# A change to a kernel

A Trainium2 kernel in raw Bass. Each change is traced through the code before it is run; then its result is given, and at the end why.

## The inputs

From the reference program:

~~~python
kernel_name = 'mk_audio_tower_d1_tok_audfeat256_r4_bad35e'
~~~

The reference program's inputs, by name, type and shape:

~~~text
x: float32 [64, 4, 256]
L0_tok_W1: float32 [64, 4]
L0_tok_b1: float32 [64]
L0_tok_W2: float32 [64, 64]
L0_tok_b2: float32 [64]
L0_tok_W3: float32 [64, 4]
L0_tok_b3: float32 [64]
L0_tok_W4: float32 [64, 64]
L0_tok_b4: float32 [64]
L0_attn_Wq: float32 [64, 64]
L0_attn_bq: float32 [64]
L0_attn_Wk: float32 [64, 64]
L0_attn_bk: float32 [64]
L0_attn_Wv: float32 [64, 64]
L0_attn_bv: float32 [64]
L0_attn_Wg: float32 [64, 192]
L0_attn_bg: float32 [192]
L0_attn_input_bias: float32 [64]
L0_attn_norm_scale: float32 [64]
L0_ffn_Wr: float32 [64, 8]
L0_ffn_br: float32 [8]
L0_ffn_W1: float32 [8, 64, 64]
L0_ffn_b1: float32 [8, 64]
L0_ffn_g1: float32 [8, 64]
L0_ffn_be1: float32 [8, 64]
L0_ffn_m1: float32 [8, 64]
L0_ffn_v1: float32 [8, 64]
L0_ffn_W2: float32 [8, 64, 64]
L0_ffn_b2: float32 [8, 64]
L0_ffn_g2: float32 [8, 64]
L0_ffn_be2: float32 [8, 64]
L0_ffn_m2: float32 [8, 64]
L0_ffn_v2: float32 [8, 64]
L0_ffn_Wo: float32 [8, 64, 64]
L0_ffn_bo: float32 [8, 64]
~~~

## The kernel

This version passes the check below. Parts that the changes do not touch are left out, as marked.

~~~python
from contextlib import ExitStack
import concourse.bass as bass
from concourse import mybir
F32 = mybir.dt.float32
ALU = mybir.AluOpType
ACT = mybir.ActivationFunctionType
AX_X = mybir.AxisListType.X
P = 128
D = 64
T = 256
NB = 64
GB = 8
SB = GB // 2
G = NB // GB
PC = SB * T
HC = PC // 2
# ... lines 17 to 23 stand in the diff
NFC = NB // 2 * T // FC
TOK_EPS, RMS_EPS, BN_EPS = 1e-5, 1e-8, 1e-3
# ... lines 26 to 32 stand in the diff
    with ExitStack() as ctx:
        def sb(name, shape):
            return ctx.enter_context(nc.sbuf_tensor(name, shape, F32))
        def sem(name):
            return ctx.enter_context(nc.semaphore(name))
        ident = sb("ident", [P, P])
        mean_mat = sb("mean_mat", [P, P])
# ... lines 40 to 60 left out
        decay_ends = sb("decay_ends", [P, G * GB])
        X = sb("X", [4, GB * T])
        A = sb("A", [P, GB * T])
        CT = sb("CT", [P, PC])
        Z = sb("Z", [P, GB * T])
        U = sb("U", [P, GB * UW])
        UF = sb("UF", [P, GB * UW])
        SQ = sb("SQ", [P, PC])
        XC_IS = sb("XC_IS", [P, PC])
        RS_FS = sb("RS_FS", [P, PC])
        LF_UT = sb("LF_UT", [P, PC])
        LI = sb("LI", [P, PC])
        K_NN = sb("K_NN", [P, PC])
# ... lines 74 to 76 left out
        EO = sb("EO", [P, PC])
        M = sb("M", [P, SB * UW])
        NC_ = sb("NC_", [P, PC])
        HR = sb("HR", [P, PC])
        AT = sb("AT", [P, GB, 3 * C])
        ends = sb("ends", [P, GB])
        lam = sb("lam", [P, GB])
        SQL = sb("SQL", [P, PC])
        RSL = sb("RSL", [P, PC])
        zeros = sb("zeros", [P, C])
        side = sb("side", [P, 2])
        rows = SQL[0:NV, 0:P]
        bn_rows = SQL[0:NBN, P:2 * P]
        w2_raw = RSL[:, 0:P]
        w4_raw = RSL[0:D, P:2 * P]
        H1 = [A[:, 0:1024].rearrange("p (s c) -> p s c", s=2), A[:, 1024:2048].rearrange("p (s c) -> p s c", s=2)]
        H2 = [Z[:, 0:1024].rearrange("p (s c) -> p s c", s=2), Z[:, 1024:2048].rearrange("p (s c) -> p s c", s=2)]
        WM = AT[:, 0:4, 0:T]
        BOW = LF_UT[:, 0:T]
        wb = K_NN[:, :].rearrange("p (t c) -> p t c", t=2)
# ... lines 97 to 103 left out
        TB = [ctx.enter_context(nc.psum_tensor(f"TB{j}", [P, 512], F32)) for j in range(4)]
        QB = [ctx.enter_context(nc.psum_tensor(f"QB{j}", [P, 512], F32)) for j in range(4)]
# ... lines 106 to 108 left out
        Z3 = Z[:, :].rearrange("p (n c) -> p n c", c=T)
# ... lines 110 to 113 left out
        def hs(h):
            return slice(HC * h, HC * h + HC)
# ... lines 116 to 119 left out
        def hh(a, h):
            return HH[:, bass.ds(a * PC + HC * h, HC)]
        def xn2(a, h):
            return XN2[:, bass.ds(a * PC + HC * h, HC)]
        def col(name):
            i = ROWS.index(name)
            return cols[:, i:i + 1]
        def bn_cols(name):
            i = NV + BN_ROWS.index(name) * EP
            return cols[:, i:i + EP]
        neg_bf, bias_i, neg_bo, a_bias, c_bias, out_scale = (col2[:, i:i + 1] for i in range(6))
# ... lines 131 to 148 left out
        s = {n: sem(n) for n in (
            "ac_mm", "a_out", "c_out", "mix_relu", "mix_mm", "mix_add", "uf_out", "fin_mm", "fin_add", "h1_out",
            "lnc_mm", "sq_out", "xc_out", "var_mm", "rs_ln", "rs_out", "xn_out",
            "proj_mm", "f_out", "i_out", "k_out", "q_out", "v_out", "o_out", "kz_out",
            "f_abs", "f_exp", "f_log", "lf_out", "li_out", "m_out", "t1_out", "lf2_out", "lg_out",
            "o_abs", "o_exp", "o_log", "sp_out", "ee_out", "et_out",
            "fs_out", "is_out", "nc_out", "ends_out", "nd_out", "ar_out", "eu_out", "u_out", "lam_in", "lam_out",
            "ends_kept", "ik_out", "nn_out", "nq_out", "den_mm", "den_sq", "den_out",
            "at_mm", "at_out", "ut_mm", "ut_out", "av_mm", "tmp_out", "hr_a", "hr_out", "o_h",
            "sqo_out", "rms_mm", "rms_add", "rr_ln", "rr_out", "y_out", "h2_out",
            "l2c_mm", "sq2_out", "xc2_out", "var2_mm", "rs2_ln", "rs2_out", "xn2_out", "feat_out")}
# ... lines 160 to 163 left out
        def after(engine, semaphore, count):
            if not isinstance(count, int) or count > 0:
                engine.wait_ge(semaphore, count)
# ... lines 167 to 169 left out
        def _(sp):
            def load_x(g):
                return sp.dma_start(X[:, :].rearrange("d (b l) -> d b l", l=T),
                                    x[bass.ds(g * GB, GB)].rearrange("b d l -> d b l"))
# ... lines 174 to 181 left out
            for n, v in (("tok_b1", tok_b1), ("tok_b2", tok_b2), ("tok_b3", tok_b3), ("tok_b4", tok_b4), ("bq", bq),
                         ("bk", bk), ("bv", bv), ("bgi", bg[0:D]), ("bgf", bg[D:2 * D]), ("bgo", bg[2 * D:3 * D]),
                         ("input_bias", input_bias), ("norm_scale", norm_scale)):
                i = ROWS.index(n)
# ... lines 186 to 188 left out
            with sp.Fori(1, G) as g:
                sp.wait_ge(s["ac_mm"], 4 * g)
                load_x(g).then_inc(x_in, 16)
            ov = out.rearrange("(g s f n) (p r) d -> g s f p n (r d)", g=G, s=2, f=2, n=2, r=2)
            with sp.Fori(0, G) as g:
# ... lines 194 to 198 left out
            for f in range(2):
                sp.wait_ge(stored[f], 16 * 2 * G)
        @block.gpsimd
        def _(pool):
# ... lines 203 to 223 left out
            for i, v in enumerate((b1, g1, be1, m1, v1, b2, g2, be2, m2, v2)):
# ... lines 225 to 238 left out
            def turn(it, att, late):
                a, l = it - 1, it - 2
                if late:
                    for h in range(2):
                        pool.wait_ge(s["rr_out"], 2 * l + h + 1)
                        nc.gpsimd.tensor_tensor(RSL[:, hs(h)], HR[:, hs(h)], RSL[:, hs(h)], ALU.mult)\
                            .then_inc(s["y_out"], 1)
                if att:
                    pool.wait_ge(s["k_out"], 2 * a + 2)
                    pool.wait_ge(s["at_mm"], GB * a)
                    for k in range(2):
                        nc.gpsimd.tensor_tensor(KZ[:, k, :], K_NN[:, :], side[:, k:k + 1].to_broadcast([P, PC]),
                                                ALU.mult).then_inc(s["kz_out"], 1)
                    pool.wait_ge(s["m_out"], SB * a + SB)
                    nc.gpsimd.tensor_tensor(rowsof(LF_UT[:, :]), rowsof(LF_UT[:, :]), M3[:, :, 0:T], ALU.add)\
                        .then_inc(s["t1_out"], 1)
                    pool.wait_ge(s["t1_out"], a + 1)
                    nc.gpsimd.tensor_tensor(rowsof(LF_UT[:, :]), rowsof(LF_UT[:, :]), M3[:, :, 1:UW], ALU.subtract)\
# ... lines 257 to 261 left out
                    nc.gpsimd.tensor_tensor(LI[:, :], LI[:, :], NC_[:, :], ALU.add).then_inc(s["ar_out"], 1)
                    nc.gpsimd.tensor_tensor(XC_IS[:, :], XC_IS[:, :], K_NN[:, :], ALU.mult).then_inc(s["ik_out"], 1)
                    for h in range(2):
                        pool.wait_ge(s["eu_out"], a + 1)
                        pool.wait_ge(s["v_out"], 2 * a + h + 1)
                        nc.gpsimd.tensor_tensor(V[:, hs(h)], V[:, hs(h)], LI[:, hs(h)], ALU.mult)\
                            .then_inc(s["u_out"], 1)
                    for h in range(2):
                        pool.wait_ge(s["nn_out"], SB * a + 2 * h + 2)
                        nc.gpsimd.tensor_tensor(K_NN[:, hs(h)], K_NN[:, hs(h)], Q[:, hs(h)], ALU.mult)\
                            .then_inc(s["nq_out"], 1)
                    pool.wait_ge(s["sp_out"], a + 1)
                    nc.gpsimd.tensor_tensor(EO[:, :], EO[:, :], NC_[:, :], ALU.add).then_inc(s["ee_out"], 1)
                if late:
                    for n in range(SB):
                        pool.wait_ge(s["xn2_out"], 2 * l + n // 2 + 1)
                        pool.wait_ge(s["feat_out"], SB * l + n)
                        nc.gpsimd.tensor_tensor(feat[:, :], feat[:, :], XN2[:, bass.ds(l * PC + T * n, T)], ALU.add)\
# ... lines 280 to 282 left out
            with pool.Fori(3, G + 1) as it:
                turn(it, True, True)
            turn(G + 1, False, True)
            pool.wait_ge(b["bo_out"], 1)
            def residual(g):
                for f in range(2):
                    after(pool, b["res"], 2 * g - 1 + f)
                    nc.gpsimd.tensor_tensor(rowsof(R1[f]), rowsof(hh(g, f)),
                                            BOW.unsqueeze(1).to_broadcast([P, 2, T]), ALU.add).then_inc(b["res_a"], 1)
            residual(0)
            with pool.Fori(1, G) as g:
                residual(g)
        @block.scalar
        def _(act):
            act.wait_ge(w_cleared, 2)
            for i, w in enumerate((Wg[:, D:2 * D], Wg[:, 0:D], Wk, Wq, Wv, Wg[:, 2 * D:3 * D])):
                for h in range(2):
                    act.dma_start(wproj[half[h], i, D * h:D * h + D], w).then_inc(att_loaded, 16)
            nc.scalar.preload_act_table_set(LN_EXP)
            act.wait_ge(derived, 6)
            def relu(it, k, js):
                for i, j in enumerate(js):
                    act.wait_ge(s["mix_add"], 28 * it + 4 * k + i + 1)
                    nc.scalar.activation(U3[:, 2 * j:2 * j + 2, 1:UW], Z3[:, 2 * j:2 * j + 2, :], ACT.Relu)\
                        .then_inc(s["mix_relu"], 1)
# ... lines 308 to 321 stand in the diff
                    for h in range(2):
                        act.wait_ge(s["o_h"], 2 * l + h + 1)
                        nc.scalar.activation(SQL[:, hs(h)], HR[:, hs(h)], ACT.Square).then_inc(s["sqo_out"], 1)
                if att:
                    for h in range(2):
# ... lines 327 to 353 stand in the diff
                        nc.scalar.activation(LF_UT[:, hs(h)], QB[2 + h][:, :], ACT.Identity, bias=neg_bf, scale=-1.0)\
                            .then_inc(s["f_out"], 1)
                    for h in range(2):
# ... lines 357 to 371 stand in the diff
                        nc.scalar.activation(V[:, hs(h)], QB[2 + h][:, :], ACT.Identity, bias=col("bv"))\
                            .then_inc(s["v_out"], 1)
                    for h in range(2):
# ... lines 375 to 400 stand in the diff
                    nc.scalar.activation(SQ[:, :], EO[:, :], ACT.Abs).then_inc(s["o_abs"], 1)
                    act.wait_ge(s["o_abs"], a + 1)
# ... lines 403 to 428 stand in the diff
                        nc.scalar.activation(UF3[half[1], 2 * j:2 * j + 2, 0:T - 1],
# ... lines 430 to 435 stand in the diff
                        nc.scalar.activation(SQ[:, C * n:C * n + C], QB[n][:, C:2 * C], ACT.Identity,
                                             scale=lam[:, 2 * n:2 * n + 1]).then_inc(s["tmp_out"], 1)
                if mix:
                    for h in range(2):
                        act.wait_ge(s["fin_add"], 2 * it + h + 1)
                        nc.scalar.activation(hh(it, h), Z[:, hs(h)], ACT.Relu, bias=c_bias).then_inc(s["h1_out"], 1)
# ... lines 442 to 444 left out
            with act.Fori(3, G) as it:
                turn(it, True, True, True)
            turn(G, False, True, True)
            turn(G + 1, False, False, True)
            act.wait_ge(setup_out, 4)
            for i, n in enumerate(("v1", "v2")):
                nc.scalar.activation(bn_s[:, i, :], bn_cols(n), ACT.Ln, bias=BN_EPS).then_inc(bn_ln, 1)
            act.wait_ge(bn_ln, 2)
            nc.scalar.activation(bn_s[:, :, :], bn_s[:, :, :], ACT.Exp, scale=-0.5).then_inc(bn_rs, 1)
            for t in range(2):
                act.wait_ge(b["nmx"], 1)
                nc.scalar.activation(wx[:, t, :], QB[t][:, 0:E], ACT.Exp, bias=wmx[:, t:t + 1],
                                     accum_out=wsm[:, t:t + 1]).then_inc(b["ex"], 1)
            act.wait_ge(bn_ready, 7)
            def h1(g, t):
                for k in range(2):
                    act.wait_ge(b["l1_mm"], 16 * g + 2 * t + k + 1)
                    nc.scalar.activation(H1[t % 2][:, k, :], TB[k][:, :], ACT.Relu, bias=bn_t[:, 0, t % EP:t % EP + 1],
                                         scale=bn_s[:, 0, t % EP:t % EP + 1]).then_inc(b["h1"], 1)
            def h2(g, t):
                for k in range(2):
                    act.wait_ge(b["l2_mm"], 16 * g + 2 * t + k + 1)
                    nc.scalar.activation(H2[t % 2][:, k, :], TB[2 + k][:, :], ACT.Relu,
                                         bias=bn_t[:, 1, t % EP:t % EP + 1],
                                         scale=bn_s[:, 1, t % EP:t % EP + 1]).then_inc(b["h2"], 1)
# ... lines 470 to 475 left out
            with act.Fori(1, G) as g:
                experts(g)
            h2(G - 1, 2 * EP - 1)
        @block.tensor
        def _(pe):
            pe.wait_ge(id_ready, 2)
            pe.wait_ge(mix_loaded, 16 * N_MIX)
            pe.transpose(TB[0][:, 0:P], w2_raw, ident[:, :]).then_inc(setup_mm, 1)
            pe.transpose(TB[1][:, 0:D], w4_raw, ident[0:D, 0:D]).then_inc(setup_mm, 1)
            pe.wait_ge(rows_loaded, 16 * NV)
            pe.transpose(TB[2][:, 0:NV], rows, ident[0:NV, 0:NV]).then_inc(setup_mm, 1)
            pe.wait_ge(bn_loaded, 16 * N_BN)
            pe.transpose(TB[3][:, 0:NBN], bn_rows, ident[0:NBN, 0:NBN]).then_inc(setup_mm, 1)
# ... lines 489 to 498 stand in the diff
                freed = (None, "rs_ln", "f_out", "i_out", "k_out", "q_out")[p]
                for h in range(2):
                    if p == 0:
                        pe.wait_ge(s["xn_out"], 2 * a + h + 1)
                        if late:
                            pe.wait_ge(s["rms_add"], 2 * l + h + 1)
                    else:
# ... lines 506 to 523 stand in the diff
            def turn(it, mix, att, late):
# ... lines 525 to 533 stand in the diff
                    pe.wait_ge(s["hr_out"], SB * a)
                    for h in range(2):
                        pe.wait_ge(s["h1_out"], 2 * a + h + 1)
# ... lines 537 to 545 stand in the diff
                            .then_inc(s["rms_mm"], 1)
                if att:
                    for h in range(2):
                        pe.wait_ge(s["xc_out"], 2 * a + h + 1)
                        pe.wait_ge(s["sq_out"], 2 * a + h + 1)
# ... lines 551 to 592 stand in the diff
                        pe.wait_ge(s["at_out"], GB * a + 6 + h + 1)
                        for c in range(4):
                            mm = pe.transpose(QB[h][:, C * c:C * c + C], V[:, HC * h + C * c:HC * h + C * c + C],
                                              ident[:, :])
# ... lines 597 to 607 stand in the diff
                        pe.wait_ge(s["ut_out"], 2 * a + n // 2 + 1)
                        if n < 2:
                            pe.wait_ge(s["ut_out"], 2 * a + n + 1)
                        else:
                            pe.wait_ge(s["den_sq"], 2 * a + n - 1)
                        for c, w in ((0, T), (1, C)):
                            for k in range(2):
                                mm = pe.matmul(QB[n][half[k], T * c:T * c + w],
                                               LF_UT[:, C * (2 * n + c) + D * k:C * (2 * n + c) + D * k + D],
                                               AT[:, SB * k + n, T * c:T * c + w], start=True, stop=True)
                        mm.then_inc(s["av_mm"], 1)
                if mix:
                    for h in range(2):
                        pe.wait_ge(s["uf_out"], 8 * it + 4 * h + 4)
                        for k in range(2):
                            n = SB * k + 2 * h
                            mm = pe.matmul(TB[h][half[k], :], w4T[:, :], UF3[:, n:n + 2, 0:T], start=True, stop=True)
                        mm.then_inc(s["fin_mm"], 1)
# ... lines 626 to 628 left out
            turn(1, True, True, False)
            turn(2, True, True, True)
            with pe.Fori(3, G) as it:
                turn(it, True, True, True)
            turn(G, False, True, True)
            turn(G + 1, False, False, True)
# ... lines 635 to 641 stand in the diff
                    .then_inc(b["lg_mm"], 1)
            for t in range(2):
                pe.wait_ge(b["wb"], t + 1)
                for p in range(EP):
                    mm = pe.matmul(TB[p][:, P * t:P * t + P], wb[:, t, P * p:P * p + P], ident[:, :],
                                   start=True, stop=True)
# ... lines 648 to 655 left out
            def l1(g, t):
                for k in range(2):
                    pe.wait_ge(b["h1"], 16 * g + 2 * t)
                    pe.matmul(TB[k][:, :], fw1[:, k, t % EP, :], xn2(g, t // EP), start=True, stop=True)\
                        .then_inc(b["l1_mm"], 1)
            def l2(g, t):
                for k in range(2):
                    pe.wait_ge(b["h1"], 16 * g + 2 * t + k + 1)
                    pe.wait_ge(b["h2"], 16 * g + 2 * t)
                    pe.matmul(TB[2 + k][:, :], fw2[:, t % EP, :], H1[t % 2][:, k, :], start=True, stop=True)\
                        .then_inc(b["l2_mm"], 1)
            def l3(g, t):
                f, p = t // EP % 2, t % EP
                if p == 0:
                    after(pe, b["res"], 2 * g - 1 + f)
# ... lines 671 to 676 left out
            def turn_out(g, f):
                pe.wait_ge(b["res"], 2 * g + f + 1)
                after(pe, b["tr_out"], 4 * g - 2 + 2 * f)
# ... lines 680 to 696 left out
            with pe.Fori(1, G) as g:
                experts(g)
            l2(G - 1, 2 * EP - 1)
            l3(G - 1, 2 * EP - 2)
            l3(G - 1, 2 * EP - 1)
            turn_out(G - 1, 1)
        @block.vector
        def _(dve):
# ... lines 705 to 707 left out
            for m, v in ((mean_mat, 1.0 / D), (sum_mat, 1.0)):
# ... lines 709 to 713 left out
            nc.vector.tensor_tensor(center_mat[:, :], ident[:, :], mean_mat[:, :], ALU.subtract).then_inc(mats, 1)
            for i, (dst, src) in enumerate(((w2T[:, :], TB[0][:, 0:P]), (w4T[:, :], TB[1][:, 0:D]),
                                            (cols[:, 0:NV], TB[2][:, 0:NV]), (cols[:, NV:NV + NBN], TB[3][:, 0:NBN]))):
# ... lines 717 to 719 left out
            nc.vector.tensor_scalar(neg_bf, col("bgf"), -1.0, None, ALU.mult).then_inc(derived, 1)
            nc.vector.tensor_scalar(bias_i, col("bgi"), col("input_bias"), 0.1, ALU.add, ALU.mult).then_inc(derived, 1)
            nc.vector.tensor_scalar(neg_bo, col("bgo"), -1.0, None, ALU.mult).then_inc(derived, 1)
            nc.vector.tensor_tensor(a_bias, col("tok_b1"), col("tok_b2"), ALU.add).then_inc(derived, 1)
            nc.vector.scalar_tensor_tensor(out=c_bias, in0=col("tok_b4"), scalar=2.0, in1=col("tok_b3"),
                                           op0=ALU.mult, op1=ALU.add).then_inc(derived, 1)
            nc.vector.tensor_scalar(out_scale, col("norm_scale"), RMS_SCALE ** 0.5, None, ALU.mult)\
# ... lines 727 to 729 left out
            def add(it, k, js):
                for i, j in enumerate(js):
                    dve.wait_ge(s["mix_mm"], 28 * it + 4 * k + i + 1)
                    nc.vector.tensor_tensor(Z[:, tc(j)], TB[j][:, :], A[:, tc(j)], ALU.add).then_inc(s["mix_add"], 1)
            def scores(a, bs):
                for bb in bs:
                    dve.wait_ge(s["at_mm"], GB * a + bb + 1)
                    nc.vector.tensor_tensor(AT[:, bb, :], QB[SCORE_BANK[bb]][:, 0:3 * C], causal[:, :], ALU.mult)\
                        .then_inc(s["at_out"], 1)
            def turn(it, mix, att, late):
# ... lines 740 to 747 stand in the diff
                    dve.wait_ge(s["nn_out"], SB * a)
                    for h in range(2):
# ... lines 750 to 756 stand in the diff
                        dve.wait_ge(s["den_out"], l + 1)
                        dve.wait_ge(s["rms_mm"], 2 * l + h + 1)
                        nc.vector.tensor_tensor(RSL[:, hs(h)], QB[2 + h][:, :], K_NN[:, hs(h)], ALU.add)\
                            .then_inc(s["rms_add"], 1)
                if att:
                    for h in range(2):
                        dve.wait_ge(s["xc_out"], 2 * a + h + 1)
                        dve.wait_ge(s["rs_out"], 2 * a + h + 1)
# ... lines 765 to 777 stand in the diff
                    for h in range(2):
                        dve.wait_ge(s["proj_mm"], 12 * a + 4 + h + 1)
                        nc.vector.tensor_scalar(K_NN[:, hs(h)], QB[2 + h][:, :], col("bk"), 1.0 / 8.0, ALU.add,
                                                ALU.mult).then_inc(s["k_out"], 1)
                    for h in range(2):
                        dve.wait_ge(s["proj_mm"], 12 * a + 6 + h + 1)
                        nc.vector.tensor_scalar(Q[:, hs(h)], QB[h][:, :], col("bq"), None, ALU.add)\
                            .then_inc(s["q_out"], 1)
                    dve.wait_ge(s["i_out"], 2 * a + 2)
                    nc.vector.tensor_scalar(LI[:, :], LI[:, :], 10.0, None, ALU.mult).then_inc(s["li_out"], 1)
                    dve.wait_ge(s["f_log"], a + 1)
                    nc.vector.scalar_tensor_tensor(out=LF_UT[:, :], in0=LF_UT[:, :], scalar=0.0, in1=SQ[:, :],
                                                   op0=ALU.min, op1=ALU.subtract).then_inc(s["lf_out"], 1)
                    dve.wait_ge(s["lf_out"], a + 1)
                    dve.wait_ge(s["li_out"], a + 1)
                    for n in range(SB):
# ... lines 794 to 809 stand in the diff
                                                     0.0, ALU.add, ALU.min).then_inc(s["nc_out"], 1)
                    dve.wait_ge(s["nc_out"], GB * a + GB)
                    dve.wait_ge(s["nd_out"], a)
                    dve.wait_ge(s["ends_kept"], a)
                    dve.wait_ge(s["lam_in"], 2 * a)
                    nc.vector.tensor_copy(ends[:, :].unsqueeze(2), NC3[:, :, C - 1:C]).then_inc(s["ends_out"], 1)
                    dve.wait_ge(s["ends_out"], a + 1)
                    nc.vector.scalar_tensor_tensor(out=NC3, in0=ends[:, :].unsqueeze(2).to_broadcast([P, GB, C]),
                                                   scalar=REF, in1=NC3, op0=ALU.mult, op1=ALU.subtract)\
                        .then_inc(s["nd_out"], 1)
                    nc.vector.tensor_scalar(lam[:, 0:GB:2], ends[:, 0:GB:2], 1.0 - REF, None, ALU.mult)\
                        .then_inc(s["lam_in"], 1)
# ... lines 822 to 837 stand in the diff
                    dve.wait_ge(s["fs_out"], a + 1)
                    dve.wait_ge(s["ik_out"], a + 1)
                    dve.wait_ge(s["kz_out"], 2 * a + 2)
                    for n in range(SB):
                        r = slice(T * n, T * n + T)
# ... lines 843 to 855 stand in the diff
                    for n in range(SB):
                        dve.wait_ge(s["tmp_out"], SB * a + n + 1)
                        nc.vector.scalar_tensor_tensor(out=HR3[:, n, C:T], in0=SQ[:, C * n:C * n + C],
# ... lines 859 to 875 stand in the diff
            with dve.Fori(3, G) as it:
                turn(it, True, True, True)
            turn(G, False, True, True)
            turn(G + 1, False, False, True)
            dve.wait_ge(bn_rs, 1)
            for i, (gn, bn, mn) in enumerate((("g1", "b1", "m1"), ("g2", "b2", "m2"))):
                nc.vector.tensor_tensor(bn_s[:, i, :], bn_s[:, i, :], bn_cols(gn), ALU.mult).then_inc(bn_ready, 1)
                nc.vector.tensor_tensor(bn_t[:, i, :], bn_cols(bn), bn_cols(mn), ALU.subtract).then_inc(bn_ready, 1)
            dve.wait_ge(bn_ready, 4)
            nc.vector.tensor_tensor(bn_t[:, :, :], bn_t[:, :, :], bn_s[:, :, :], ALU.mult).then_inc(bn_ready, 1)
            dve.wait_ge(bn_ready, 5)
            for i, ben in enumerate(("be1", "be2")):
                nc.vector.tensor_tensor(bn_t[:, i, :], bn_t[:, i, :], bn_cols(ben), ALU.add).then_inc(bn_ready, 1)
            dve.wait_ge(ffn_loaded, 16 * N_FFN)
            nc.vector.tensor_scalar(wr[:, :], wr[:, :], 1.0 / NB, None, ALU.mult).then_inc(bn_ready, 1)
# ... lines 891 to 894 left out
            nc.vector.tensor_scalar(wmx, wmx, -1.0, None, ALU.mult).then_inc(b["nmx"], 1)
# ... lines 896 to 898 left out
            for t in range(2):
                nc.vector.tensor_scalar(wn[:, t, :], wx[:, t, :], wrc[:, t:t + 1], None, ALU.mult)\
# ... lines 901 to 906 left out
            for p in range(EP):
                nc.vector.tensor_copy(WM[:, p, :], TB[p][:, 0:T]).then_inc(b["w_out"], 1)
# ... lines 909 to 912 left out
            def weigh(g, t):
                for k in range(2):
                    dve.wait_ge(b["h2"], 16 * g + 2 * t + k + 1)
                    v = rowsof(H2[t % 2][:, k, :])
                    nc.vector.tensor_tensor(v, v, WM[:, t % EP, :].unsqueeze(1).to_broadcast([P, 2, T]), ALU.mult)\
                        .then_inc(b["hw"], 1)
            def finish(g, f):
                dve.wait_ge(b["l3_mm"], 2 * g + f + 1)
                dve.wait_ge(b["res_a"], 2 * g + f + 1)
                after(dve, b["tr_mm"], 2 * g - 1 + f)
                nc.vector.tensor_tensor(RES[f], QB[f][:, :], R1[f], ALU.add).then_inc(b["res"], 1)
# ... lines 924 to 942 left out
            with dve.Fori(1, G) as g:
                experts(g)
            finish(G - 1, 1)
            token_major(G - 1, 1)
# ... lines 947 to 964 left out
~~~

## The check

Each version is built for the chip and then run in the instruction-level simulator with its race detector on. The run must end, and the outputs must be finite and agree with the reference within bounds. A version can fail by a data race, a semaphore race, a deadlock, NaN or inf, wrong values, a read of memory that it has not written, or a refusal by the build. The simulator fills memory that was never written with NaN and refuses most reads of bytes that still belong to an earlier tile.

## Change 1, to the kernel above

~~~diff
--- before.py
+++ after.py
@@ -17,7 +17,7 @@
 C = 128
 REF = 0.45
 E = 8
-LN_EXP = "natural_log_exp_and_others"
+LN_EXP, LN, EXP_TANH = "natural_log_exp_and_others", "natural_log", "exp_and_others"
 EP = E // 2
 UW = T + 1
 FC = 512
@@ -26,7 +26,9 @@
 ROWS = ["tok_b1", "tok_b2", "tok_b3", "tok_b4", "bq", "bk", "bv", "bgi", "bgf", "bgo", "input_bias", "norm_scale"]
 BN_ROWS = ["b1", "g1", "be1", "m1", "v1", "b2", "g2", "be2", "m2", "v2"]
 NV, NBN = len(ROWS), len(BN_ROWS) * EP
-SCORE_BANK = (0, 1, 2, 3, 2, 3, 0, 1)
+SCORE_BANK = (0, 1, 2, 3, 0, 1, 0, 1)
+JS = (2, 3, 0, 1)
+JS_LAST = (0, 2, 1, 3)
 RMS_SCALE = 2.0 ** 40
 def build(nc, x, tok_W1, tok_b1, tok_W2, tok_b2, tok_W3, tok_b3, tok_W4, tok_b4, Wq, bq, Wk, bk, Wv, bv,
           Wg, bg, input_bias, norm_scale, Wr, br, W1, b1, g1, be1, m1, v1, W2, b2, g2, be2, m2, v2, Wo, bo, out):
@@ -308,14 +310,14 @@
             def turn(it, mix, att, late):
                 a, l = it - 1, it - 2
                 if mix:
-                    for j in range(4):
-                        act.wait_ge(s["ac_mm"], 4 * it + j + 1)
+                    for i, j in enumerate(JS):
+                        act.wait_ge(s["ac_mm"], 4 * it + i + 1)
                         nc.scalar.activation(A3[half[0], 2 * j:2 * j + 2, :], rowsof(TB[j][half[0], :]), ACT.Identity,
                                              bias=a_bias[half[0], :]).then_inc(s["a_out"], 1)
                         nc.scalar.activation(A3[half[1], 2 * j:2 * j + 2, ::-1], rowsof(TB[j][half[0], :]),
                                              ACT.Identity, bias=a_bias[half[0], :]).then_inc(s["a_out"], 1)
-                    for j in range(4):
-                        act.wait_ge(s["a_out"], 8 * it + 2 * j + 2)
+                    for i, j in enumerate(JS):
+                        act.wait_ge(s["a_out"], 8 * it + 2 * i + 2)
                         nc.scalar.activation(U3[:, 2 * j:2 * j + 2, 1:UW], A3[:, 2 * j:2 * j + 2, :], ACT.Relu)\
                             .then_inc(s["mix_relu"], 1)
                 if late:
@@ -327,27 +329,31 @@
                         act.wait_ge(s["lnc_mm"], 2 * a + h + 1)
                         nc.scalar.activation(SQ[:, hs(h)], QB[h][:, :], ACT.Square).then_inc(s["sq_out"], 1)
                 if mix:
-                    relu(it, 0, range(4))
+                    relu(it, 0, JS)
+                nc.scalar.preload_act_table_set(LN)
                 if late:
                     for h in range(2):
                         act.wait_ge(s["rms_add"], 2 * l + h + 1)
                         nc.scalar.activation(RSL[:, hs(h)], RSL[:, hs(h)], ACT.Ln, scale=RMS_SCALE)\
                             .then_inc(s["rr_ln"], 1)
+                if att:
+                    for h in range(2):
+                        act.wait_ge(s["var_mm"], 2 * a + h + 1)
+                        nc.scalar.activation(RS_FS[:, hs(h)], QB[h][:, :], ACT.Ln, bias=TOK_EPS)\
+                            .then_inc(s["rs_ln"], 1)
+                nc.scalar.preload_act_table_set(EXP_TANH)
+                if att:
+                    for h in range(2):
+                        act.wait_ge(s["rs_ln"], 2 * a + h + 1)
+                        nc.scalar.activation(RS_FS[:, hs(h)], RS_FS[:, hs(h)], ACT.Exp, scale=-0.5)\
+                            .then_inc(s["rs_out"], 1)
+                if late:
                     for h in range(2):
                         act.wait_ge(s["rr_ln"], 2 * l + h + 1)
                         nc.scalar.activation(RSL[:, hs(h)], RSL[:, hs(h)], ACT.Exp, scale=-0.5)\
                             .then_inc(s["rr_out"], 1)
-                if att:
-                    for h in range(2):
-                        act.wait_ge(s["var_mm"], 2 * a + h + 1)
-                        nc.scalar.activation(RS_FS[:, hs(h)], QB[h][:, :], ACT.Ln, bias=TOK_EPS)\
-                            .then_inc(s["rs_ln"], 1)
-                    for h in range(2):
-                        act.wait_ge(s["rs_ln"], 2 * a + h + 1)
-                        nc.scalar.activation(RS_FS[:, hs(h)], RS_FS[:, hs(h)], ACT.Exp, scale=-0.5)\
-                            .then_inc(s["rs_out"], 1)
-                if mix:
-                    relu(it, 1, range(4))
+                if mix:
+                    relu(it, 1, JS)
                 if att:
                     for h in range(2):
                         act.wait_ge(s["proj_mm"], 12 * a + h + 1)
@@ -357,15 +363,15 @@
                         act.wait_ge(s["proj_mm"], 12 * a + 2 + h + 1)
                         nc.scalar.activation(LI[:, hs(h)], QB[h][:, :], ACT.Tanh, bias=bias_i, scale=0.1)\
                             .then_inc(s["i_out"], 1)
-                    nc.scalar.preload_act_table_set(LN_EXP)
                     act.wait_ge(s["f_out"], 2 * a + 2)
                     nc.scalar.activation(SQ[:, :], LF_UT[:, :], ACT.Abs).then_inc(s["f_abs"], 1)
                     act.wait_ge(s["f_abs"], a + 1)
                     nc.scalar.activation(SQ[:, :], SQ[:, :], ACT.Exp, scale=-1.0).then_inc(s["f_exp"], 1)
+                    nc.scalar.preload_act_table_set(LN_EXP)
                     act.wait_ge(s["f_exp"], a + 1)
                     nc.scalar.activation(SQ[:, :], SQ[:, :], ACT.Ln, bias=1.0).then_inc(s["f_log"], 1)
                 if mix:
-                    relu(it, 2, range(4))
+                    relu(it, 2, JS)
                 if att:
                     for h in range(2):
                         act.wait_ge(s["proj_mm"], 12 * a + 8 + h + 1)
@@ -375,26 +381,19 @@
                         act.wait_ge(s["proj_mm"], 12 * a + 10 + h + 1)
                         nc.scalar.activation(EO[:, hs(h)], QB[h][:, :], ACT.Identity, bias=neg_bo, scale=-1.0)\
                             .then_inc(s["o_out"], 1)
-                if late:
-                    for h in range(2):
-                        act.wait_ge(s["l2c_mm"], 2 * l + h + 1)
-                        nc.scalar.activation(SQL[:, hs(h)], QB[2 + h][:, :], ACT.Square).then_inc(s["sq2_out"], 1)
-                if mix:
-                    relu(it, 3, range(4))
+                if mix:
+                    relu(it, 3, JS)
                 if att:
                     act.wait_ge(s["lf2_out"], a + 1)
                     nc.scalar.activation(RS_FS[:, :], LF_UT[:, :], ACT.Exp).then_inc(s["fs_out"], 1)
                     act.wait_ge(s["lg_out"], a + 1)
                     nc.scalar.activation(XC_IS[:, :], LI[:, :], ACT.Exp).then_inc(s["is_out"], 1)
-                if late:
-                    for h in range(2):
-                        act.wait_ge(s["var2_mm"], 2 * l + h + 1)
-                        nc.scalar.activation(RSL[:, hs(h)], QB[h][:, :], ACT.Ln, bias=TOK_EPS)\
-                            .then_inc(s["rs2_ln"], 1)
-                    for h in range(2):
-                        act.wait_ge(s["rs2_ln"], 2 * l + h + 1)
-                        nc.scalar.activation(RSL[:, hs(h)], RSL[:, hs(h)], ACT.Exp, scale=-0.5)\
-                            .then_inc(s["rs2_out"], 1)
+                if mix:
+                    relu(it, 4, JS)
+                if late:
+                    for h in range(2):
+                        act.wait_ge(s["l2c_mm"], 2 * l + h + 1)
+                        nc.scalar.activation(SQL[:, hs(h)], QB[2 + h][:, :], ACT.Square).then_inc(s["sq2_out"], 1)
                 if att:
                     act.wait_ge(s["lf_out"], a + 1)
                     act.wait_ge(s["o_out"], 2 * a + 2)
@@ -403,26 +402,24 @@
                     nc.scalar.activation(SQ[:, :], SQ[:, :], ACT.Exp, scale=-1.0).then_inc(s["o_exp"], 1)
                     act.wait_ge(s["o_exp"], a + 1)
                     nc.scalar.activation(SQ[:, :], SQ[:, :], ACT.Ln, bias=1.0).then_inc(s["o_log"], 1)
-                if mix:
-                    relu(it, 4, range(4))
                 if att:
                     act.wait_ge(s["ar_out"], a + 1)
                     nc.scalar.activation(LI[:, :], LI[:, :], ACT.Exp).then_inc(s["eu_out"], 1)
                     act.wait_ge(s["lam_in"], 2 * a + 2)
                     nc.scalar.activation(lam[:, :], lam[:, :], ACT.Exp).then_inc(s["lam_out"], 1)
                 if mix:
-                    relu(it, 5, range(4))
-                if att:
-                    for h in range(2):
-                        act.wait_ge(s["ut_mm"], 2 * a + h + 1)
-                        nc.scalar.activation(LF_UT[:, hs(h)], QB[h][:, :], ACT.Identity).then_inc(s["ut_out"], 1)
-                    for h in range(2):
-                        act.wait_ge(s["den_mm"], 2 * a + h + 1)
-                        nc.scalar.activation(K_NN[:, hs(h)], QB[2 + h][:, :], ACT.Square).then_inc(s["den_sq"], 1)
-                    act.wait_ge(s["ee_out"], a + 1)
-                    nc.scalar.activation(EO[:, :], EO[:, :], ACT.Exp, scale=-1.0).then_inc(s["et_out"], 1)
-                if mix:
-                    for i, j in enumerate((0, 2, 1, 3)):
+                    relu(it, 5, JS)
+                if late:
+                    for h in range(2):
+                        act.wait_ge(s["var2_mm"], 2 * l + h + 1)
+                        nc.scalar.activation(RSL[:, hs(h)], QB[2 + h][:, :], ACT.Ln, bias=TOK_EPS)\
+                            .then_inc(s["rs2_ln"], 1)
+                    for h in range(2):
+                        act.wait_ge(s["rs2_ln"], 2 * l + h + 1)
+                        nc.scalar.activation(RSL[:, hs(h)], RSL[:, hs(h)], ACT.Exp, scale=-0.5)\
+                            .then_inc(s["rs2_out"], 1)
+                if mix:
+                    for i, j in enumerate(JS_LAST):
                         act.wait_ge(s["mix_add"], 28 * it + 24 + i + 1)
                         nc.scalar.activation(UF3[half[0], 2 * j:2 * j + 2, 1:T], Z3[half[0], 2 * j:2 * j + 2, 0:T - 1],
                                              ACT.Relu).then_inc(s["uf_out"], 1)
@@ -430,6 +427,14 @@
                                              Z3[half[1], 2 * j:2 * j + 2, T - 2::-1],
                                              ACT.Relu).then_inc(s["uf_out"], 1)
                 if att:
+                    for h in range(2):
+                        act.wait_ge(s["ut_mm"], 2 * a + h + 1)
+                        nc.scalar.activation(LF_UT[:, hs(h)], QB[h][:, :], ACT.Identity).then_inc(s["ut_out"], 1)
+                    for h in range(2):
+                        act.wait_ge(s["den_mm"], 2 * a + h + 1)
+                        nc.scalar.activation(K_NN[:, hs(h)], QB[2 + h][:, :], ACT.Square).then_inc(s["den_sq"], 1)
+                    act.wait_ge(s["ee_out"], a + 1)
+                    nc.scalar.activation(EO[:, :], EO[:, :], ACT.Exp, scale=-1.0).then_inc(s["et_out"], 1)
                     act.wait_ge(s["lam_out"], a + 1)
                     for n in range(SB):
                         act.wait_ge(s["av_mm"], SB * a + n + 1)
@@ -489,10 +494,10 @@
             pe.wait_ge(setup_out, 4)
             pe.wait_ge(cleared, 6)
             def layer(it, k, js):
-                for i, j in enumerate(js):
-                    pe.wait_ge(s["mix_relu"], 28 * it + 4 * k + j + 1)
+                for j in js:
+                    pe.wait_ge(s["mix_relu"], 28 * it + 4 * k + JS.index(j) + 1)
                     if k == 0:
-                        pe.wait_ge(s["c_out"], 4 * it + j + 1)
+                        pe.wait_ge(s["c_out"], 4 * it + JS.index(j) + 1)
                     pe.matmul(TB[j][:, :], w2T[:, :], U3[:, 2 * j:2 * j + 2, 0:T], start=True, stop=True)\
                         .then_inc(s["mix_mm"], 1)
             def project(a, l, p, late):
@@ -506,18 +511,18 @@
                         pe.wait_ge(s[freed], 2 * a + h + 1)
                     pe.matmul(QB[2 - 2 * (p % 2) + h][:, :], wproj[:, p, :], XC_IS[:, hs(h)], start=True, stop=True)\
                         .then_inc(s["proj_mm"], 1)
-            def scores(a, l, bs, late):
+            def scores(a, bs):
                 for bb in bs:
                     k, n = bb // SB, bb % SB
                     bank = QB[SCORE_BANK[bb]]
                     if bb < 2:
                         pe.wait_ge(s["o_out"], 2 * a + bb + 1)
                     elif bb < 4:
-                        pe.wait_ge(s["xc2_out"], 2 * l + bb - 1) if late else pe.wait_ge(s["v_out"], 2 * a + bb - 1)
+                        pe.wait_ge(s["v_out"], 2 * a + bb - 1)
                     elif bb < 6:
+                        pe.wait_ge(s["at_out"], GB * a + bb - 3)
+                    else:
                         pe.wait_ge(s["at_out"], GB * a + bb - 1)
-                    else:
-                        pe.wait_ge(s["rs2_ln"], 2 * l + bb - 5) if late else pe.wait_ge(s["at_out"], GB * a + bb - 5)
                     pe.matmul(bank[:, 0:T], KZ[:, k, T * n:T * n + C], Q[:, T * n:T * n + T], start=True, stop=True)
                     pe.matmul(bank[:, T:T + C], KZ[:, k, T * n + C:T * n + T], Q[:, T * n + C:T * n + T],
                               start=True, stop=True).then_inc(s["at_mm"], 1)
@@ -525,9 +530,10 @@
                 a, l = it - 1, it - 2
                 if mix:
                     pe.wait_ge(x_in, 16 * it + 16)
-                    pe.wait_ge(s["fin_add"], 2 * it)
-                    pe.wait_ge(s["mix_add"], 28 * it)
-                    for j in range(4):
+                    after(pe, s["mix_add"], 28 * it)
+                    for j in JS:
+                        if j < 2:
+                            after(pe, s["fin_add"], 2 * it - 1 + j)
                         pe.matmul(TB[j][:, :], wac[:, :], X[:, tc(j)], start=True, stop=True)\
                             .then_inc(s["ac_mm"], 1)
                 if att:
@@ -537,9 +543,8 @@
                         pe.matmul(QB[h][:, :], center_mat[:, :], hh(a, h), start=True, stop=True)\
                             .then_inc(s["lnc_mm"], 1)
                 if mix:
-                    layer(it, 0, range(4))
-                if late:
-                    pe.wait_ge(s["hr_out"], SB * l + SB)
+                    layer(it, 0, JS)
+                if late:
                     for h in range(2):
                         pe.wait_ge(s["sqo_out"], 2 * l + h + 1)
                         pe.matmul(QB[2 + h][:, :], mean_mat[:, :], SQL[:, hs(h)], start=True, stop=True)\
@@ -551,42 +556,46 @@
                         pe.matmul(QB[h][:, :], mean_mat[:, :], SQ[:, hs(h)], start=True, stop=True)\
                             .then_inc(s["var_mm"], 1)
                 if mix:
-                    layer(it, 1, range(4))
+                    layer(it, 1, JS)
                 if att:
                     for p in range(4):
                         project(a, l, p, late)
                 if mix:
-                    layer(it, 2, range(4))
+                    layer(it, 2, JS)
                 if att:
                     for p in range(4, 6):
                         project(a, l, p, late)
+                if mix:
+                    layer(it, 3, JS)
+                if att:
+                    pe.wait_ge(s["kz_out"], 2 * a + 2)
+                    pe.wait_ge(s["q_out"], 2 * a + 2)
+                    scores(a, range(0, 4))
+                if mix:
+                    layer(it, 4, JS)
                 if late:
                     for h in range(2):
                         if att:
-                            pe.wait_ge(s["v_out"], 2 * a + h + 1)
+                            pe.wait_ge(s["at_out"], GB * a + 3 + h)
                         else:
                             pe.wait_ge(s["rms_add"], 2 * l + h + 1)
                         pe.wait_ge(s["h2_out"], 2 * l + h + 1)
                         pe.matmul(QB[2 + h][:, :], center_mat[:, :], hh(l, h), start=True, stop=True)\
                             .then_inc(s["l2c_mm"], 1)
                 if att:
-                    pe.wait_ge(s["kz_out"], 2 * a + 2)
-                    pe.wait_ge(s["q_out"], 2 * a + 2)
-                    scores(a, l, range(0, 4), late)
-                if mix:
-                    layer(it, 3, range(4))
-                if late:
-                    for h in range(2):
-                        if att:
-                            pe.wait_ge(s["at_out"], GB * a + h + 1)
+                    scores(a, range(4, 6))
+                if mix:
+                    layer(it, 5, JS)
+                if att:
+                    scores(a, range(6, 8))
+                if late:
+                    for h in range(2):
                         pe.wait_ge(s["sq2_out"], 2 * l + h + 1)
-                        pe.matmul(QB[h][:, :], mean_mat[:, :], SQL[:, hs(h)], start=True, stop=True)\
+                        pe.wait_ge(s["xc2_out"], 2 * l + h + 1)
+                        pe.matmul(QB[2 + h][:, :], mean_mat[:, :], SQL[:, hs(h)], start=True, stop=True)\
                             .then_inc(s["var2_mm"], 1)
-                if att:
-                    scores(a, l, range(4, 8), late)
-                if mix:
-                    layer(it, 4, range(4))
-                    layer(it, 5, range(4))
+                if mix:
+                    layer(it, 6, JS_LAST)
                 if att:
                     for h in range(2):
                         pe.wait_ge(s["u_out"], 2 * a + h + 1)
@@ -597,11 +606,10 @@
                         mm.then_inc(s["ut_mm"], 1)
                     for h in range(2):
                         pe.wait_ge(s["nq_out"], 2 * a + h + 1)
-                        pe.wait_ge(s["at_out"], GB * a + 4 + h + 1)
+                        if late:
+                            pe.wait_ge(s["rs2_ln"], 2 * l + h + 1)
                         pe.matmul(QB[2 + h][:, :], sum_mat[:, :], K_NN[:, hs(h)], start=True, stop=True)\
                             .then_inc(s["den_mm"], 1)
-                if mix:
-                    layer(it, 6, (0, 2, 1, 3))
                 if att:
                     pe.wait_ge(s["at_out"], GB * a + GB)
                     for n in range(SB):
@@ -635,7 +643,6 @@
             pe.wait_ge(ffn_loaded, 16 * N_FFN)
             pe.wait_ge(s["feat_out"], SB * G)
             pe.wait_ge(bn_ready, 8)
-            pe.wait_ge(s["rs2_ln"], 2 * G)
             for t in range(2):
                 pe.matmul(QB[t][:, 0:E], feat[:, P * t:P * t + P], wr[:, :], start=True, stop=False)
                 pe.matmul(QB[t][:, 0:E], ones_row[:, :], br_row[:, :], start=False, stop=True)\
@@ -740,8 +747,8 @@
                 a, l = it - 1, it - 2
                 if mix:
                     dve.wait_ge(s["fin_add"], 2 * it)
-                    for j in range(4):
-                        dve.wait_ge(s["ac_mm"], 4 * it + j + 1)
+                    for i, j in enumerate(JS):
+                        dve.wait_ge(s["ac_mm"], 4 * it + i + 1)
                         nc.vector.tensor_copy(CT[half[j // 2], 512 * (j % 2):512 * (j % 2) + 512], TB[j][half[1], :])\
                             .then_inc(s["c_out"], 1)
                 if att:
@@ -750,7 +757,7 @@
                         dve.wait_ge(s["sq_out"], 2 * a + h + 1)
                         nc.vector.tensor_copy(XC_IS[:, hs(h)], QB[h][:, :]).then_inc(s["xc_out"], 1)
                 if mix:
-                    add(it, 0, range(4))
+                    add(it, 0, JS)
                 if late:
                     dve.wait_ge(s["xn2_out"], 2 * l)
                     for h in range(2):
@@ -765,13 +772,7 @@
                         nc.vector.tensor_tensor(XC_IS[:, hs(h)], XC_IS[:, hs(h)], RS_FS[:, hs(h)], ALU.mult)\
                             .then_inc(s["xn_out"], 1)
                 if mix:
-                    add(it, 1, range(4))
-                if late:
-                    for h in range(2):
-                        dve.wait_ge(s["y_out"], 2 * l + h + 1)
-                        nc.vector.scalar_tensor_tensor(out=hh(l, h), in0=RSL[:, hs(h)], scalar=out_scale,
-                                                       in1=hh(l, h), op0=ALU.mult, op1=ALU.add)\
-                            .then_inc(s["h2_out"], 1)
+                    add(it, 1, JS)
                 if att:
                     if late:
                         dve.wait_ge(s["rms_add"], 2 * l + 2)
@@ -794,16 +795,17 @@
                         nc.vector.tensor_tensor_scan(M3[:, n, 1:UW], LF_UT[:, T * n:T * n + T], LI[:, T * n:T * n + T],
                                                      0.0, ALU.add, ALU.max).then_inc(s["m_out"], 1)
                 if mix:
-                    add(it, 2, range(4))
-                if late:
-                    for h in range(2):
-                        dve.wait_ge(s["sq2_out"], 2 * l + h + 1)
-                        nc.vector.tensor_copy(xn2(l, h), QB[2 + h][:, :]).then_inc(s["xc2_out"], 1)
+                    add(it, 2, JS)
+                if late:
+                    for h in range(2):
+                        dve.wait_ge(s["y_out"], 2 * l + h + 1)
+                        nc.vector.scalar_tensor_tensor(out=hh(l, h), in0=RSL[:, hs(h)], scalar=out_scale,
+                                                       in1=hh(l, h), op0=ALU.mult, op1=ALU.add)\
+                            .then_inc(s["h2_out"], 1)
+                if mix:
+                    add(it, 3, JS)
                 if att:
                     scores(a, range(0, 4))
-                if mix:
-                    add(it, 3, range(4))
-                if att:
                     dve.wait_ge(s["lf2_out"], a + 1)
                     for c in range(GB):
                         nc.vector.tensor_tensor_scan(NC_[:, C * c:C * c + C], LF_UT[:, C * c:C * c + C], zeros[:, :],
@@ -822,16 +824,14 @@
                     nc.vector.tensor_scalar(lam[:, 1:GB:2], ends[:, 1:GB:2], REF, None, ALU.mult)\
                         .then_inc(s["lam_in"], 1)
                     nc.vector.tensor_copy(decay_ends[:, bass.ds(a * GB, GB)], ends[:, :]).then_inc(s["ends_kept"], 1)
-                    scores(a, range(4, 8))
-                if late:
-                    for h in range(2):
-                        dve.wait_ge(s["xc2_out"], 2 * l + h + 1)
-                        dve.wait_ge(s["rs2_out"], 2 * l + h + 1)
-                        nc.vector.tensor_tensor(xn2(l, h), xn2(l, h), RSL[:, hs(h)], ALU.mult)\
-                            .then_inc(s["xn2_out"], 1)
-                if mix:
-                    add(it, 4, range(4))
-                if att:
+                if mix:
+                    add(it, 4, JS)
+                if late:
+                    for h in range(2):
+                        dve.wait_ge(s["sq2_out"], 2 * l + h + 1)
+                        nc.vector.tensor_copy(xn2(l, h), QB[2 + h][:, :]).then_inc(s["xc2_out"], 1)
+                if att:
+                    scores(a, range(4, 6))
                     dve.wait_ge(s["o_log"], a + 1)
                     nc.vector.scalar_tensor_tensor(out=EO[:, :], in0=EO[:, :], scalar=0.0, in1=SQ[:, :],
                                                    op0=ALU.max, op1=ALU.add).then_inc(s["sp_out"], 1)
@@ -843,13 +843,21 @@
                         nc.vector.tensor_tensor_scan(K_NN[:, r], RS_FS[:, r], XC_IS[:, r], 0.0, ALU.mult, ALU.add)\
                             .then_inc(s["nn_out"], 1)
                 if mix:
-                    add(it, 5, range(4))
+                    add(it, 5, JS)
+                if att:
+                    scores(a, range(6, 8))
+                if mix:
+                    add(it, 6, JS_LAST)
+                if late:
+                    for h in range(2):
+                        dve.wait_ge(s["xc2_out"], 2 * l + h + 1)
+                        dve.wait_ge(s["rs2_out"], 2 * l + h + 1)
+                        nc.vector.tensor_tensor(xn2(l, h), xn2(l, h), RSL[:, hs(h)], ALU.mult)\
+                            .then_inc(s["xn2_out"], 1)
                 if att:
                     dve.wait_ge(s["den_sq"], 2 * a + 2)
                     nc.vector.tensor_scalar(K_NN[:, :], K_NN[:, :], 1e-12, RMS_EPS, ALU.max, ALU.mult)\
                         .then_inc(s["den_out"], 1)
-                if mix:
-                    add(it, 6, (0, 2, 1, 3))
                 if att:
                     if late:
                         dve.wait_ge(s["y_out"], 2 * l + 2)
@@ -859,17 +867,18 @@
                                                        scalar=lam[:, 2 * n + 1:2 * n + 2], in1=QB[n][:, T:T + C],
                                                        op0=ALU.mult, op1=ALU.add).then_inc(s["hr_a"], 1)
                         nc.vector.tensor_copy(HR3[:, n, 0:C], QB[n][:, 0:C]).then_inc(s["hr_out"], 1)
+                if mix:
+                    for h in range(2):
+                        dve.wait_ge(s["fin_mm"], 2 * it + h + 1)
+                        nc.vector.tensor_tensor(Z[:, hs(h)], TB[h][:, :], CT[:, hs(h)], ALU.add)\
+                            .then_inc(s["fin_add"], 1)
+                if att:
                     dve.wait_ge(s["et_out"], a + 1)
                     for h in range(2):
                         dve.wait_ge(s["hr_out"], SB * a + 2 * h + 2)
                         dve.wait_ge(s["hr_a"], SB * a + 2 * h + 2)
                         nc.vector.tensor_tensor(HR[:, hs(h)], HR[:, hs(h)], EO[:, hs(h)], ALU.mult)\
                             .then_inc(s["o_h"], 1)
-                if mix:
-                    for h in range(2):
-                        dve.wait_ge(s["fin_mm"], 2 * it + h + 1)
-                        nc.vector.tensor_tensor(Z[:, hs(h)], TB[h][:, :], CT[:, hs(h)], ALU.add)\
-                            .then_inc(s["fin_add"], 1)
             turn(0, True, False, False)
             turn(1, True, True, False)
             turn(2, True, True, True)
~~~

### Trace

1. The diff, in order.
- Constants: `LN`, `EXP_TANH`, `JS`, `JS_LAST`; `SCORE_BANK` ends 0,1,0,1.
- ScalarE: mix and relu loops follow `JS`; all `Ln` of RSL and RS_FS precede the `Exp`s; preload calls move; sq2 moves after relu 4; rs2 reads `QB[2 + h]` after relu 5; the uf relus precede ut/den/et.
- TensorE: `layer` indexes counts by `JS.index(j)`; `scores` drops `l` and `late`; the ac matmuls take per-bank `fin_add` waits; the `hr_out` wait before rms goes; l2c, scores, var2, layer 6 and den move; the final `rs2_ln` wait goes.
- VectorE: adds follow `JS`; h2, xc2, xn2, scores, add 6 and fin_add move.

2. Do `JS` counts match? The first relus increment `mix_relu` in order 2,3,0,1, so j=2 is count 28it+1 and j=0 is 28it+3. `layer` waits 28it+4k+JS.index(j)+1, giving 1 for j=2 and 3 for j=0. Its matmuls go out in `JS` order and `add` and `relu` enumerate the same order. A turn has 4+6·4=28 relus and 28 adds. Layer 6 waits 28it+25 to +28, from `relu(it, 5, JS)`; it issues in `JS_LAST`, and `add(it, 6, JS_LAST)` and the uf loop both enumerate it. fin h=0 waits `uf_out` 8it+4, meaning j=0 and j=2, exactly n=0,1 and 4,5. The counts agree.

3. Are TB banks free at the ac matmuls? `after(pe, s["mix_add"], 28 * it)` covers TB2 and TB3, last read by add 6. TB0 needs fin_add h=0 of the previous turn, count 2it-1; TB1 needs 2it. `2 * it - 1 + j` gives both. At it=0 the counts -1 and 0 are skipped, at it=1 they are 1 and 2. The copies into CT wait `fin_add` 2it and `ac_mm` 4it+i+1 in `JS` order. A, U and Z pairs are overwritten only after ac_mm, itself after every add. Z is read by h1 on ScalarE before that queue's next relus, which gate layer 0 and so add 0.

4. Does fin_add overwrite Z too early? Z[:, 0:512] is pair j=0 and Z[:, 512:1024] is j=1; `fin_mm` h waited uf_out 8it+4 and 8it+8, which follow both reads. Closed.

5. Banks 0 and 1 in one turn: lnc, var, p=1, p=3, p=5, scores 0/1, 4/5, 6/7, ut, av. Scores 0/1 wait `o_out`. Scores 4/5 wait `at_out` 8a+1 and 8a+2. Scores 6/7 wait 8a+5 and 8a+6. ut waits 8a+7 and 8a+8. Each count is the read of the previous tenant, since VectorE reads bb in order 0..7. av n=0,1 wait `ut_out`. No write overtakes its reader.

6. Banks 2 and 3: rms, p=0, p=2, p=4, scores 2/3, l2c, var2, den, av. Scores 2/3 wait `v_out` 2a+1, 2a+2. l2c waits `at_out` 8a+3, 8a+4. var2 waits both `sq2_out` and `xc2_out`, the two readers of l2c, and xc2 itself waits sq2, so two engines never read together. den waits `rs2_ln` when late; at turn 1 the ut waits already cover scores 2/3. In turn G+1 l2c waits `rms_add`. All are ordered.

7. Was the removed `hr_out` wait needed? With att the lnc block waits hr_out 4a = 4l+4, covering it. In turn G+1 that block is absent. rms h=0 writes QB2 after `sqo_out` 2l+1, which follows `o_h` 2l+1, and o_h waits only hr_out 4l+2. The QB2 copy (n=2) and QB3 copy (n=3) are nevertheless earlier in the VectorE queue. The Trainium skill (VectorE: DVE Perf Modes) describes a drain after each Vector operation, the next starting only when the pipe empties unless it is not held, while warning that this drain does not make a same-engine read-after-write safe. Here the hazard is an old PSUM read against a later write by another engine, reached through a later operation's completion. The printed lnc wait relies on the same property: hr_out stands for hr_a too. h=1 has hr_out 4l+4. This holds.

8. Was the final `rs2_ln` wait needed? The router writes QB0/1, no longer used by var2. `feat_out` 4G still follows the last xn2, which waits rs2_out, so QB2/3 are free as well.

9. SBUF reuse. RSL: rs2_ln rewrites it after `var2_mm`, from sq2, from l2c, from `h2_out`, the last reader of y. SQL: sq2 follows rms_mm through h2; the next sqo follows rs2_ln, which waited var2_mm. LF_UT: ut_out follows ut_mm, which waited at_out 8a+7, issued after the nc scans, and u_out after ar. SQ: tmp follows at_out 8a+8, issued after the `sp_out` read. EO: o_h now ends the turn, but the next o_out needs proj_mm, from a later VectorE xn. HR: the hr writes wait y_out 2l+2. Nothing is exposed.

10. Can the new queues deadlock? For a middle late turn, PE layer 4 needs relu 3, which needs add 3. The h2 step ahead of add 3 needs pool y, which needs rr_out, ahead of relu 1. DVE scores 0..3 need only PE scores 0..3, after layer 3. nc scans need lf2 from the pool, from m_out, before add 2. add 4 comes before xc2, and ScalarE relu 4 comes before sq2; l2c follows layer 4, so sq2 then xc2 proceed.

11. Continuing: scores 4/5 follow l2c. o_log follows sq2, then sp, nn (fs from ScalarE, ik from pool), add 5 and scores 6/7. relu 5 needs eu and lam, from ar and lam_in before add 4. var2 precedes layer 6, and rs2 precedes the uf relus while needing only var2. add 6 precedes xn2. den waits nq and rs2_ln; ut waits u_out. den_out waits den_sq after ut on ScalarE, et waits ee after nq, and av, tmp, hr, fin, fin_add, o_h follow. Pool lines 257 to 261 are left out; no changed line depends on their order beyond lf2, lg and ar, whose inputs now come no later in the chain. No cycle appears. Turn G+1 (only late) runs rms, l2c, sq2, xc2, var2, rs2, xn2 without a mix dependency.

12. Activation tables. Relu sits in every set by the Trainium skill (ScalarE: Activation LUTs); exp_and_others holds exp, tanh and abs. The same page says a compiler pass places a load before an activation needing one, so turn G+1's Ln after `EXP_TANH` is served. The page does not list a set "natural_log"; its existence is the one unseen name, and a bad name would be a build refusal.

13. Forecast: every moved bank access meets its count, with no race or cycle found. The riskiest new access is the turn G+1 rms write into QB2, closed by o_h standing behind the hr copies in VectorE's queue. Residual doubt lies in that order and in the set name. A pass is expected.

Verdict before the run: it passes the check (chance of passing: 84 in 100).

### Result

The version passed the check.

## Why change 1 passed

A near version failed with a data race:

~~~text
PsumBankConflict: PSUM bank conflict (core 0): Activation READ(QB0) and the earlier DVE READ(QB0) both use PSUM bank 4, partitions 0-31, and nothing orders them: the earlier instruction is DVE instruction #215 and engine Activation is only synchronized with DVE instructions through #214.
Prior Instruction I-3134 : DVE TensorTensor wait:S[at_mm]>=15 out=[dt.float32@AT_set+2304:[[3072, 128], [1, 384]]] in=[dt.float32@QB0_set:[[512, 128], [1, 384]], dt.float32@causal_set:[[384, 128], [1, 384]]] op=AluOpType.mult  update:S[at_out]++1
[cut]
~~~

From that version to this one:

~~~diff
--- before.py
+++ after.py
@@ -413,5 +413,5 @@
                     for h in range(2):
                         act.wait_ge(s["var2_mm"], 2 * l + h + 1)
-                        nc.scalar.activation(RSL[:, hs(h)], QB[h][:, :], ACT.Ln, bias=TOK_EPS)\
+                        nc.scalar.activation(RSL[:, hs(h)], QB[2 + h][:, :], ACT.Ln, bias=TOK_EPS)\
                             .then_inc(s["rs2_ln"], 1)
                     for h in range(2):
~~~

The easiest place to break was the second layer norm's variance read on ScalarE, because the change moves var2 from banks QB0/QB1 to QB2/QB3. The writer is now `pe.matmul(QB[2 + h][:, :], mean_mat[:, :], SQL[:, hs(h)], ...)`. The reader matches it: `nc.scalar.activation(RSL[:, hs(h)], QB[2 + h][:, :], ACT.Ln, bias=TOK_EPS)`. That read waits `var2_mm`, and the matmul had waited `sq2_out` and `xc2_out`, so VectorE's last read of that bank is finished.

The near version read `QB[h]`. There `var2_mm` does not order VectorE's read, since QB0 and QB1 hold scores 6 and 7, which VectorE multiplies by `causal` into AT at the same stage. The message names VectorE's `at_mm` >= 15 read, which is 8·1+6+1, so a=1 and bb=6. ScalarE was synchronized only through #214, likely the last add 5, which `relu(it, 5, JS)` awaits, and the scores read is #215. Apart from the conflict, `Ln` would have taken scores as variances (not run).

The deciding rule comes from the message and the PSUM page: two engines may not use one bank and quadrant unordered, reads included. The next tenant is held too: den waits `rs2_ln` before rewriting QB2/QB3.

The trace in hindsight. The forecast was right. Step 6 decided it: var2 waits `sq2_out` and `xc2_out`, and den waits `rs2_ln`. It did not spell out that the `Ln` read must use the same bank as var2; step 1 only recorded that read as `QB[2 + h]`, and step 13 named the rms write as riskiest instead. The pass settles for this check step 7's doubt about the removed `hr_out` wait; the near message's "through #214" likewise counts synchronization as a prefix of VectorE's queue. It also settles step 12's guess that the set name `natural_log` is accepted. Step 11 left pool lines 257 to 261 open; the pass shows no deadlock there. None of this settles behaviour on the chip.

To carry over. When a matmul moves to another PSUM bank, check that each reader of its result names the new bank, and that no other engine's read of the bank and quadrant actually named is left unordered, reads against reads included.
